# A change to a kernel

A Trainium2 kernel in raw Bass. Each change is traced through the code before it is run; then its result is given, and at the end why.

## The inputs

From the reference program:

~~~python
kernel_name = 'mk_gnn_preln_d2_gnn_r8_b4b69a'
~~~

The reference program's inputs, by name, type and shape:

~~~text
x: float32 [12500, 128]
src: int32 [200000]
dst: int32 [200000]
edge_type_460: int32 [200000]
L0_gnn_Wn_w: float32 [128, 128]
L0_gnn_Wn_b: float32 [128]
L0_gnn_Wg_w: float32 [128, 128]
L0_gnn_Wg_b: float32 [128]
L0_gnn_Wa_w: float32 [128, 128]
L0_gnn_Wa_b: float32 [128]
L1_gnn_emb_rel: float32 [460, 128]
L1_gnn_attn_fc_w: float32 [128, 384]
L1_gnn_attn_fc2_w: float32 [1, 128]
L1_gnn_loop_weight: float32 [128, 128]
~~~

## The kernel

This version passes the check below. Parts that the changes do not touch are left out, as marked.

~~~python
from contextlib import ExitStack
import concourse.bass as bass
from concourse import mybir
F32 = mybir.dt.float32
BF16 = mybir.dt.bfloat16
I32 = mybir.dt.int32
ALU = mybir.AluOpType
ACT = mybir.ActivationFunctionType
AX = mybir.AxisListType.X
P = 128
NODES, D = 12500, 128
EDGES = 200000
# ... lines 13 to 17 left out
BLOCKS = -(-(CHUNKS + TILES) // P)
ROWS = BLOCKS * P
ITEMS = ROWS
W = 4
# ... lines 22 to 33 left out
SRC_HI, SRC_LO, LANES = 13, 8, 8
G = 7
# ... lines 36 to 42 left out
STACK = 3 * HIGHS
PACK = 16384
S = 16
QUAD = 4
# ... lines 47 to 50 left out
def wait(eng, sem, value):
    if isinstance(value, int) and value <= 0:
        return
    eng.wait_ge(sem, value)
# ... lines 55 to 58 left out
class Core:
# ... lines 60 to 69 left out
    def sem(self, name):
        if self.cleared is not None:
            self.cleared.append(self.nc.alloc_semaphore(name=name))
            return self.cleared[-1]
        return self.ctx.enter_context(self.nc.semaphore(name))
# ... lines 75 to 80 left out
def bc(ap, shape):
    return ap.to_broadcast(shape)
def stage_constants(nc, k):
    with ExitStack() as ctx:
        c = Core(nc, ctx)
        zeroed, made = c.sem("c_zeroed"), c.sem("c_made")
# ... lines 87 to 102 left out
        def _(dve):
            dve.memset(k.ones[:], 1.0)
# ... lines 105 to 110 left out
def stage_load(nc, k, src, dst, typ):
    with ExitStack() as ctx:
# ... lines 113 to 120 left out
        ready, loaded, flat_in, fallen, counted = (
            c.sem("l_" + s) for s in ("ready", "loaded", "flat_in", "fallen", "counted"))
# ... lines 123 to 127 left out
        def _(sp):
            sp.dma_start(flat[:], dst.rearrange("(p j) -> p j", j=run)).then_inc(flat_in, 16)
            sp.wait_ge(ready, 4)
# ... lines 131 to 142 left out
        def _(dve):
            for n, pad in enumerate((PAD_NODE, PAD_NODE, 0)):
                dve.memset(k.raw[:, n, full, :], pad).then_inc(ready, 1)
            dve.memset(follower[:], NODES_P).then_inc(ready, 1)
# ... lines 147 to 156 left out
        def _(pe):
            pe.wait_ge(fallen, 4)
            pe.matmul(total[:, 0:1], k.ones[:], fell[:], start=True, stop=True).then_inc(counted, 1)
def stage_sort(nc, k):
    with ExitStack() as ctx:
# ... lines 162 to 179 left out
        for turn in range(2):
            with ExitStack() as inner:
                q = Core(nc, inner, clears=True)
                (rows_made, turned, taken, digits, hots, counted, link, ranked, placed, landed, loaded, read,
                 turns) = (q.sem(f"r{turn}_" + s) for s in (
                     "rows_made", "turned", "taken", "digits", "hots", "counted", "link", "ranked", "placed", "landed",
# ... lines 186 to 188 left out
                def _(dve):
# ... lines 190 to 193 left out
                    dve.wait_ge(taken, 3 * BLOCKS)
                    dve.tensor_scalar(digit_i[:], record[:, :, 1], 7 if turn else P - 1, None,
                                      ALU.arith_shift_right if turn else ALU.bitwise_and).then_inc(digits, 1)
# ... lines 197 to 231 left out
                def _(pe):
                    pe.wait_ge(rows_made, 1)
                    for m in range(3 * BLOCKS):
                        n, b = divmod(m, BLOCKS)
                        if m >= 2:
                            pe.wait_ge(taken, m - 1)
# ... lines 238 to 251 left out
                def _(act):
                    for m in range(3 * BLOCKS):
                        n, b = divmod(m, BLOCKS)
                        act.wait_ge(turned, m + 1)
                        act.copy(record[:, b * P:(b + 1) * P, n], psT[:, m % 2, 0:P]).then_inc(taken, 1)
# ... lines 257 to 272 left out
def stage_edges(nc, k, x):
    with ExitStack() as ctx:
# ... lines 275 to 279 left out
        turn = spare_rows[:, 3 * ROWS:6 * ROWS].rearrange("p (n b f) -> p n b f", n=3, b=BLOCKS)
# ... lines 281 to 300 left out
        x_in = [c.sem("e_x_in0"), c.sem("e_x_in1")]
        rated, cleared, tail_in, varied, rooted = (c.sem("e_" + n) for n in ("rated", "cleared", "tail_in", "varied", "rooted"))
# ... lines 303 to 306 left out
        link, packs, dsts, stored, counts, totalled, tiled, chunked, numbered, gathered = (
            c.sem("e_" + n) for n in ("link", "packs", "dsts", "stored", "counts", "totalled", "tiled", "chunked",
                                      "numbered", "gathered"))
        highs, locals_, lows, srcs, turns, done, copied, kept, tiles_out, tiles_in = (
            c.sem("e_" + n) for n in ("highs", "locals", "lows", "srcs", "turns", "done", "copied", "kept", "tiles_out",
# ... lines 312 to 340 left out
        def _(dve):
# ... lines 342 to 351 left out
            link_up(dve.tensor_tensor(below[:], bc(first_tile[:].unsqueeze(1), [P, TILES, BLOCKS]),
                                      bc(k.iota[:, 0:TILES].unsqueeze(2), [P, TILES, BLOCKS]), ALU.is_le))
# ... lines 354 to 359 left out
            link_up(dve.tensor_tensor(below2[:], bc(last[:].unsqueeze(1), [P, BLOCKS, TILES]),
                                      bc(item_no[:].unsqueeze(2), [P, BLOCKS, TILES]), ALU.is_le))
# ... lines 362 to 390 left out
            link_up(dve.tensor_tensor(turn[:, 2], item[:, 1], bc(tile_node[:].unsqueeze(2), [P, BLOCKS, P]),
# ... lines 392 to 394 left out
            dve.tensor_copy(highb[:, 1], turn[:, 2]).then_inc(locals_, 1)
            link_up(dve.tensor_scalar(digit[:, 1], packed[:], PACK - 1, None, ALU.bitwise_and))
            link_up(dve.tensor_copy(item[:, 0], digit[:, 1]))
            link_up(dve.tensor_scalar(mask[:], turn[:, 2], 0.0, None, ALU.is_ge))
            link_up(dve.scalar_tensor_tensor(mask[:], turn[:, 2], float(P), mask[:], ALU.is_lt, ALU.mult))
            wide = bc(spare[:].unsqueeze(1), [P, BLOCKS, P])
            link_up(dve.tensor_tensor(item[:, 0], item[:, 0], wide, ALU.subtract))
            link_up(dve.tensor_tensor(item[:, 0], item[:, 0], mask[:], ALU.mult))
            dve.tensor_tensor(turn[:, 1], item[:, 0], wide, ALU.add).then_inc(srcs, 1)
            link_up(dve.tensor_scalar(packed[:], packed[:], 14, None, ALU.arith_shift_right))
            link_up(dve.tensor_scalar(packed[:], packed[:], LOWS - 1, None, ALU.bitwise_and))
            dve.tensor_copy(turn[:, 0], packed[:]).then_inc(lows, 1)
# ... lines 407 to 410 left out
        def _(pe):
            pe.wait_ge(counts, 1)
            pe.matmul(totals[:, 0:TILES], k.ones[:], count[:], start=True, stop=True).then_inc(totalled, 1)
# ... lines 414 to 416 left out
            for q, (f, b0) in enumerate(quads):
# ... lines 418 to 423 left out
                for b in range(b0, min(b0 + 4, BLOCKS)):
                    mm = pe.transpose(turned[:, q % 6, b - b0, :], turn[:, f, b, :], k.ident[:])
                mm.then_inc(turns, 1)
        @block.scalar
        def _(act):
            act.wait_ge(k.zeroed, 1)
            act.dma_start(k.table_d[SPOTS:SPOTS + PG * ALIGN, :].rearrange("(q p j) d -> p q (j d)", p=P, j=2),
                          bc(k.zero[:].unsqueeze(1), [P, PG, 2 * WIDE])).then_inc(k.emptied, 16)
# ... lines 432 to 446 left out
            act.copy(tile_rows[:], totals[0:BLOCKS, P:2 * P]).then_inc(copied, 1)
# ... lines 448 to 451 left out
            for q, (f, b0) in enumerate(quads):
# ... lines 453 to 455 left out
                act.copy(place[:, b0 * P:(b0 + m) * P], turned[:, q % 6, 0:m, :]).then_inc(done, 1)
def stage_buckets(nc, k, w):
    with ExitStack() as ctx:
# ... lines 459 to 463 left out
        M = SRC_HI * LANES
# ... lines 465 to 494 left out
        link, hots, counted, summed, turned, copied, numbered, wts, bias_in, biased = (
            c.sem("b_" + n) for n in ("link", "hots", "counted", "summed", "turned", "copied", "numbered", "wts", "bias_in",
# ... lines 497 to 504 left out
        def _(dve):
# ... lines 506 to 525 left out
            link_up(dve.scalar_tensor_tensor(k.skip.rearrange("p (c b) -> p c b", b=BANKED),
                                             k.cols[:, 1].rearrange("p (c b) -> p c b", b=BANKED), float(NODES_P),
                                             bc(lane_row[:].unsqueeze(1), [P, ITEMS // BANKED, BANKED]), ALU.is_ge, ALU.mult))
# ... lines 529 to 536 left out
            dve.tensor_tensor(k.biases[:, 1], k.biases[:, 1], k.biases[:, 2], ALU.add).then_inc(biased, 1)
            dve.wait_ge(counted, 1)
            found = ps[0:M, 0:PARTS * SRC_LO * LANES].rearrange("p (v c) -> p v c", c=LANES)
            link_up(dve.tensor_tensor(lanes[0:M], found, bc(same_lane[0:M].unsqueeze(1), [M, PARTS * SRC_LO, LANES]), ALU.mult))
            link_up(dve.tensor_reduce(lane_sum[0:M], lanes[0:M], AX, ALU.add))
            for n in range(PARTS):
                link_up(dve.tensor_tensor(spread[0:M, n], bc(lane_sum[0:M, n * SRC_LO:(n + 1) * SRC_LO].unsqueeze(1), [M, SRC_HI, SRC_LO]),
                                          bc(same_hi[0:M].unsqueeze(2), [M, SRC_HI, SRC_LO]), ALU.mult))
# ... lines 545 to 556 left out
            for n in range(PARTS):
                link_up(dve.tensor_tensor(passed[:], bc(upto[:, n].unsqueeze(1), [P, PB, TILES]),
                                          bc(pair_no[:].unsqueeze(2), [P, PB, TILES]), ALU.is_le))
# ... lines 560 to 570 left out
        def _(pe):
            pe.wait_ge(hots, SRC_HI + SRC_LO)
            for j in range(CALLS):
                at = slice(j * LANES, (j + 1) * LANES)
                n, at_part = divmod(j, CALLS // PARTS)
                mm = pe.matmul(ps[0:M, n * SRC_LO * LANES:(n + 1) * SRC_LO * LANES], hi_hot[:, j].rearrange("p h c -> p (h c)"),
                               lo_hot[:, :, at], start=(at_part == 0), stop=(at_part == CALLS // PARTS - 1))
            mm.then_inc(counted, 1)
            pe.wait_ge(link, marks["spread"])
            pe.matmul(ps_total[:, 0:PARTS * SRC_HI * SRC_LO], k.ones[0:M], spread[0:M].rearrange("p r h v -> p (r h v)"),
                      start=True, stop=True).then_inc(summed, 1)
            pe.wait_ge(link, marks["tile"])
            pe.transpose(ps_tile[0:2 * PARTS * PB, 0:P], pair_rows[:].rearrange("p a r b -> p (a r b)"), k.ident[:]).then_inc(turned, 1)
        @block.scalar
        def _(act):
            act.wait_ge(turned, 1)
            act.copy(k.pair_lines, ps_tile[0:2 * PARTS * PB, 0:P]).then_inc(copied, 1)
        @block.sync
        def _(sp):
            for n, name in enumerate(("L0_gnn_Wa_w", "L0_gnn_Wn_w")):
                sp.dma_start(k.mix[:, n, :], w[name]).then_inc(wts, 16)
            for n, name in enumerate(("L0_gnn_Wa_b", "L0_gnn_Wn_b", "L0_gnn_Wg_b")):
                sp.dma_start(k.biases[:, n, :], w[name].partition_broadcast(P)).then_inc(bias_in, 16)
            sp.wait_ge(wts, 32)
def stage_messages0(nc, k, x):
    with ExitStack() as ctx:
        c = Core(nc, ctx)
        RING = 4
        wide = c.sb("m_wide", [P, RING, W * P], BF16)
        member = c.sb("m_member", [P, 2, W, P])
        BOTH = TILES + LOWS
        hot = c.sb("m_hot", [P, 2, W, BOTH], BF16)
        chosen = c.sb("m_chosen", [P, W, BOTH])
        spot = c.sb("m_spot", [P, W])
        place = c.sb("m_place", [P, RING, W], I32)
        rows = c.sb("m_rows", [P, RING, W, WIDE])
        high = c.sb("m_high", [STACK, RING, W * P], BF16)
        pick = c.sb("m_pick", [STACK, 2, W * P], BF16)
        back = c.sb("m_back", [P, RING, PG, 2 * WIDE])
        match = c.sb("m_match", [P, 2, 2 * PG, P])
        ps_rows = c.ps("m_ps_rows", [P, 2, W, D])
        ps_both = c.ps("m_ps_both", [P, 2, 512])
        both = ps_both[:, :, 0:W * BOTH].rearrange("p s (w t) -> p s w t", w=W)
        ps_count = c.ps("m_ps_count", [P, 512])
        ps_sum = c.ps("m_ps_sum", [P, 2, 512])
        ps_flip = c.ps("m_ps_flip", [P, FOUR, P])
        ps_mix = ps_sum[:].rearrange("p s (t n d) -> p (s t) n d", t=2, n=2)
        spare = k.rows[:].rearrange("p t d -> p (t d)")
        def fours(at, n):
            return spare[:, at * FOUR * D:(at + n) * FOUR * D].rearrange("p (s t d) -> p s t d", s=n, t=FOUR)
        xq, hidden, hiddenT, gate, pre = (fours(*a) for a in ((0, 4), (4, 4), (8, 2), (10, 2), (12, 4)))
# ... lines 622 to 629 stand in the diff
        chunks = back[:].rearrange("p r q (j d) -> p r (q j) d", j=2)
        wide_in = [c.sem(f"m_wide_in{r}") for r in range(RING)]
        members, hots, picks, ranked, read, spots, places, types, masked, summed, rowed, counted = (
            c.sem("m_" + s) for s in ("members", "hots", "picks", "ranked", "read", "spots", "places", "types", "masked",
                                      "summed", "rowed", "counted"))
        based = c.sem("m_based")
        landed = [c.sem(f"m_landed{r}") for r in range(RING)]
        turns = c.sem("m_turns")
        back_in = [c.sem(f"m_back_in{r}") for r in range(RING)]
        filled, distances, matches, extras, totals, added, emptied = (
            c.sem("m_" + s) for s in ("filled", "distances", "matches", "extras", "totals", "added", "emptied"))
        block = ctx.enter_context(nc.Block())
        GS = ITEMS // W
        STEPS = GS // RING
        PER = STEPS // PARTS
        assert STEPS * W * RING == ITEMS and PER * PARTS == STEPS
        LAG = PER + 1
        SUMS = STEPS
        LATE = STEPS - LAG
        MINE = 3
        x_rows = x[0:FULL4 * FOUR * P, :].rearrange("(g t p) d -> g p t d", p=P, t=FOUR)
        pre_rows = k.pre_d[0:FULL4 * FOUR * P, :].rearrange("(g t p) d -> g p t d", p=P, t=FOUR)
        pre_last = k.pre_d[FULL4 * FOUR * P:, :].rearrange("(t p) d -> p t d", p=P)
        dsts = k.item_dst_d.rearrange("(g t) e -> g (t e)", t=W)
        highs = k.item_high_d.rearrange("(g t) e -> g (t e)", t=W)
        def items(g):
            return bass.ds(g * W, W)
        def pairs(h):
            return bass.ds(h * PG, PG)
        tile_of = k.pair_row[0:1, 0].rearrange("a r p -> a (r p)")
        row_of = k.pair_row[0:1, 1].rearrange("a r (g q) -> a (r g) q", q=PG)
        LEAD = 4
        UP = FOURS - FULL4
        assert W == FOUR and TILES - FULL4 * FOUR == 2 and FOURS < RING * PER
        def some(q):
            return FOUR if not isinstance(q, int) or q < FULL4 else TILES - FULL4 * FOUR
        def there(q):
            return not isinstance(q, int) or 0 <= q < FOURS
        def nodes_of(q):
            return bass.ds(q * FOUR, some(q))
        def in_front(slot):
            for g in range(-LEAD, 0):
# ... lines 672 to 675 left out
        def _(sp):
            sp.wait_ge(k.emptied, 16)
            for end in load_numbers(nc, mybir.EngineType.SP, k.end_at[:], SPOTS - 2 * ALIGN):
                sp.dma_start(k.table_d[bass.ds(end, 2 * ALIGN), :].rearrange("(q p j) d -> p q (j d)", p=P, j=2),
                             bc(k.zero[:].unsqueeze(1), [P, 2, 2 * WIDE])).then_inc(ended, 16)
# ... lines 681 to 698 left out
            def keep(g, r, i):
                q = g
                if there(q):
                    sp.wait_ge(pres, q + 1)
                    t = some(q)
                    view = pre_rows if t == FOUR else pre_last
                    sp.dma_start(group(view, q) if t == FOUR else view, pre[:, r, 0:t]).then_inc(pre_out[r], 16)
            def zeros():
                sp.wait_ge(ended, 16 * PARTS)
                for a in range(POOLED, TILES, 14):
                    for end in load_numbers(nc, mybir.EngineType.SP, k.fill_at[0:1, a:a + 14], SPOTS - ALIGN):
                        sp.dma_start(k.table_d[bass.ds(end, ALIGN), :].rearrange("(p j) d -> p (j d)", j=2),
                                     k.zero[:]).then_inc(begun, 16)
# ... lines 712 to 738 left out
            sp.dma_start(k.pair_d.rearrange("(b p) -> b p", p=P), k.pair_lines).then_inc(rows_out, 16)
            sp.wait_ge(rows_out, 16)
            for n in range(2):
                sp.dma_start(k.pair_row[:, n], k.pair_d.rearrange("(a n r p) -> a n r p", a=1, n=2, r=PARTS)[:, n, :, 0:PAIRS]
                             ).then_inc(rows_in, 16)
            run(ENDED, CLEARS, 0, True, False)
            run(CLEARS, PER, 0, False, False)
            sp.wait_ge(rows_in, 32)
# ... lines 747 to 764 left out
        @block.vector
        def _(dve):
            def matrices(g, r, i):
                s = r % 2
                wait(dve, summed, g - 1)
                dve.wait_ge(wide_in[r], 32 * (i + 1))
                dve.tensor_scalar(member[:, s].rearrange("p w e -> p (w e)"), wide[:, r], k.iota_p[:, 0:1], None,
                                  ALU.is_equal).then_inc(members, 1)
                dve.tensor_tensor(hot[:, s, :, 0:TILES], bc(k.iota[:, 0:TILES].unsqueeze(1), [P, W, TILES]),
                                  bc(k.src_tile[:, items(g)].unsqueeze(2), [P, W, TILES]), ALU.is_equal).then_inc(hots, 1)
                dve.tensor_tensor(hot[:, s, :, TILES:], bc(k.iota[:, 0:LOWS].unsqueeze(1), [P, W, LOWS]),
                                  bc(k.cols[:, 0, items(g)].unsqueeze(2), [P, W, LOWS]), ALU.is_equal).then_inc(hots, 1)
                wait(dve, ranked, g - 1)
                dve.tensor_scalar(pick[:, s], high[:, r], k.type_row[:, 0:1], None, ALU.is_equal).then_inc(picks, 1)
            def results(g, r, i):
                s = r % 2
                dve.wait_ge(ranked, g + 1)
                wait(dve, types, g)
                dve.wait_ge(hots, 2 * g + 2)
                dve.tensor_tensor(chosen[:], hot[:, s], both[:, s], ALU.mult).then_inc(read, 1)
                dve.wait_ge(read, g + 1)
                dve.tensor_reduce(spot[:], chosen[:, :, 0:TILES], AX, ALU.add).then_inc(spots, 1)
                dve.tensor_reduce(k.z_type[:, items(g)], chosen[:, :, TILES:], AX, ALU.add).then_inc(types, 1)
                dve.wait_ge(spots, g + 1)
                wait(dve, landed[r], 16 * W * i)
                dve.tensor_tensor(place[:, r], spot[:], k.skip[:, items(g)], ALU.add).then_inc(places, 1)
            def move_on(g, s, n):
                dve.wait_ge(counted, g + 1)
                wait(dve, ranked, g)
                dve.tensor_tensor(k.base[:, 1 - s], k.base[:, s], ps_count[:, 0:TILES], ALU.add).then_inc(based, 1)
            def begin(n):
                wait(dve, based, RING * PER * n + n)
                dve.tensor_copy(k.base[:, 0], k.begin[:, n]).then_inc(based, 1)
            def choose(i, r):
                h = RING * i + r
                dve.wait_ge(back_in[r], 16 * (i + 1))
                wait(dve, totals, PG * (h - 1))
                dve.tensor_tensor(match[:, r % 2, 0:MINE], bc(chunks[:, r, 0:MINE, D].unsqueeze(2), [P, MINE, P]),
                                  bc(k.iota[:].unsqueeze(1), [P, MINE, P]), ALU.is_equal).then_inc(extras, 1)
            def add(h, s):
                tiles = load_numbers(nc, mybir.EngineType.DVE, tile_of[:, pairs(h)], TILES - 1)
                dve.wait_ge(totals, PG * (h + 1))
                for q in range(PG):
                    wait(dve, added, PG * h + q)
                    mine = k.rows[:, bass.ds(tiles[q], 1), :].squeeze(1)
# ... lines 810 to 823 stand in the diff
                    dve.wait_ge(opened, q + 1)
                    dve.tensor_tensor(k.u[:, nodes_of(q), :], hidden[:, r, 0:t], gate[:, r % 2, 0:t], ALU.mult).then_inc(ready, 1)
            def slot(g, r, i):
                weigh(g + 1, (r + 1) % RING)
                lean(g + 2, (r + 2) % RING, i + (r + 2) // RING)
            def step(i, n, sums, makes=False):
                for r in range(RING):
                    g = RING * i + r
                    matrices(g, r, i)
                    if makes:
                        slot(g, r, i)
                    h = RING * (i - LAG) + r
                    if sums:
                        choose(i - LAG, r)
                    if sums and not (isinstance(h, int) and h < 2):
                        add(h - 2, r % 2)
                    if not (isinstance(g, int) and g == 0):
                        results(g - 1, (r - 1) % RING, i if r else i - 1)
                    move_on(g, r % 2, n)
            dve.memset(x_last, 0.0).then_inc(blank, 1)
            begin(0)
            in_front(slot)
            step(0, 0, False, True)
            with dve.Fori(1, MADE + 1) as i:
                step(i, 0, False, True)
            for i in range(MADE + 1, ENDED):
                step(i, 0, False, True)
            with dve.Fori(ENDED, PER) as i:
                step(i, 0, False)
            for r in range(RING):
                dve.wait_ge(pre_out[r], 16 * len(range(r, FOURS, RING)))
            dve.wait_ge(ready, FOURS)
            dve.wait_ge(rows_out, 16)
            dve.memset(k.rows[:], 0.0).then_inc(emptied, 1)
            dve.wait_ge(emptied, 1)
            dve.wait_ge(rows_in, 32)
            for n in range(1, PARTS):
                begin(n)
                step(PER * n, n, n >= 2)
                if n == 1:
                    step(PER * n + 1, n, True)
                with dve.Fori(PER * n + 1 + (n == 1), PER * (n + 1)) as i:
                    step(i, n, True)
            results(GS - 1, RING - 1, STEPS - 1)
            dve.wait_ge(types, GS)
            dve.wait_ge(places, GS)
            dve.tensor_scalar(k.skip, k.skip, 1.0, LOW, ALU.min, ALU.mult).then_inc(masked, 1)
            dve.wait_ge(masked, 1)
            dve.tensor_tensor(k.z_type[:], k.skip, k.z_type[:], ALU.add).then_inc(masked, 1)
            with dve.Fori(LATE, SUMS) as i:
                for r in range(RING):
# ... lines 875 to 877 left out
            add(RING * SUMS - 1, 1)
        @block.tensor
        def _(pe):
            def count(g, s, n):
                pe.wait_ge(hots, 2 * g + 1)
                pe.wait_ge(based, g + n + 1)
                for t in range(W):
                    mm = pe.matmul(ps_count[:, 0:TILES], k.allb[:], hot[:, s, t, 0:TILES], start=(t == 0), stop=(t == W - 1))
                mm.then_inc(counted, 1)
            def before(g, s):
                rank = both[:, s, :, 0:TILES]
                pe.matmul(rank, k.ident[:], bc(k.base[:, s].unsqueeze(1), [P, W, TILES]), start=True, stop=False)
                for t in range(W - 1):
                    pe.matmul(rank[:, t + 1:W], k.allb[:], bc(hot[:, s, t, 0:TILES].unsqueeze(1), [P, W - 1 - t, TILES]),
                              start=False, stop=False)
                for t in range(W):
                    mm = pe.matmul(rank[:, t], k.upper[:], hot[:, s, t, 0:TILES], start=False, stop=(t == W - 1))
                mm.then_inc(ranked, 1)
            def product(g, s, makes):
                tiles = load_numbers(nc, mybir.EngineType.PE, k.tile_row[0:1, items(g)], TILES - 1)
                pe.wait_ge(members, g + 1)
                if makes:
                    pe.wait_ge(ready, min(g + 1, FOURS) if isinstance(g, int) else g + 1)
                wait(pe, rowed, g - 1)
                for t in range(W):
                    mm = pe.matmul(ps_rows[:, s, t, :], member[:, s, t, :],
                                   k.u[:, bass.ds(tiles[t], 1), :].squeeze(1), start=True, stop=True)
                mm.then_inc(summed, 1)
            def kinds(g, s):
                pe.wait_ge(picks, g + 1)
                wait(pe, read, g - 1)
                for t in range(W):
                    pe.matmul(both[:, s, t, TILES:], pick[:, s, t * P:(t + 1) * P], k.type_table[:], start=True, stop=True)
            def sum_up(h, r):
                pe.wait_ge(matches, h + 1)
                pe.wait_ge(extras, h + 1)
                wait(pe, added, PG * (h - 1))
                for q in range(PG):
                    for j in range(2):
                        mm = pe.matmul(total[:, r % 2, q], match[:, r % 2, 2 * q + j], chunks[:, r, 2 * q + j, 0:D],
                                       start=(j == 0), stop=(j == 1))
                    mm.then_inc(totals, 1)
            def mix(q, r):
# ... lines 921 to 928 stand in the diff
                    pe.wait_ge(scaled, q + 1)
                    wait(pe, taken, q)
                    for t in range(some(q)):
                        mm = pe.transpose(ps_flip[:, t, :], hidden[:, r, t, :], k.ident[:])
                    mm.then_inc(flipped, 1)
            def slot(g, r, i):
                mix(g + 2, (r + 2) % RING)
                flip(g + 3, (r + 3) % RING)
            def step(i, n, sums, makes=False):
                for r in range(RING):
                    g = RING * i + r
                    if makes:
                        slot(g, r, i)
                    count(g, r % 2, n)
                    product(g, r % 2, makes)
                    kinds(g, r % 2)
                    before(g, r % 2)
                    h = RING * (i - LAG) + r
                    if sums and not (isinstance(h, int) and h == 0):
                        sum_up(h - 1, (r - 1) % RING)
            in_front(slot)
            step(0, 0, False, True)
            with pe.Fori(1, MADE + 1) as i:
                step(i, 0, False, True)
            for i in range(MADE + 1, ENDED):
                step(i, 0, False, True)
            with pe.Fori(ENDED, PER) as i:
                step(i, 0, False)
            pe.wait_ge(pres, FOURS)
            for n in range(1, PARTS):
                step(PER * n, n, n >= 2)
                if n == 1:
                    step(PER * n + 1, n, True)
                with pe.Fori(PER * n + 1 + (n == 1), PER * (n + 1)) as i:
                    step(i, n, True)
            with pe.Fori(LATE, SUMS) as i:
                for r in range(RING):
                    sum_up(RING * i + r - 1, (r - 1) % RING)
            sum_up(RING * SUMS - 1, RING - 1)
        @block.scalar
        def _(act):
            def send(i, r):
                g = RING * i + r
                wait(act, landed[r], 16 * W * i)
                act.wait_ge(summed, g + 1)
                act.copy(rows[:, r, :, 0:D], ps_rows[:, r % 2])
                act.copy(rows[:, r, :, D], k.src_low[:, items(g)]).then_inc(rowed, 1)
            def choose(i, r, a):
                h = RING * i + r
                act.wait_ge(back_in[r], 16 * (i + 1))
                wait(act, totals, PG * (h - 1))
                for n in range(a, 2 * PG):
                    op = act.activation(match[:, r % 2, n], k.iota[:], ACT.Abs, scale=-1.0, bias=chunks[:, r, n, D:D + 1])
                op.then_inc(distances, 1)
                act.wait_ge(distances, h + 1)
                act.activation(match[:, r % 2, a:2 * PG], match[:, r % 2, a:2 * PG], ACT.Relu, scale=-1.0,
                               bias=k.ones[:, 0:1]).then_inc(matches, 1)
            def fetch_x(q, r):
                if there(q) and some(q) == FOUR:
                    wait(act, scaled, q - RING + 1)
                    act.dma_start(xq[:, r], group(x_rows, q)).then_inc(x_in[r], 16)
            def scale(q, r, turn):
                if there(q):
                    full = some(q) == FOUR
                    act.wait_ge(x_in[r] if full else last_in, 16 * (turn + 1) if full else 32)
                    wait(act, ready, q - RING + 1)
                    for t in range(some(q)):
                        at = bass.ds(q * FOUR + t, 1)
                        op = act.activation(hidden[:, r, t], xq[:, r, t] if full else x_last[:, t], ACT.Relu,
                                            scale=k.rate[:, 0, at], bias=k.rate[:, 1, at])
                    op.then_inc(scaled, 1)
            def take(q, r):
                if there(q):
                    act.wait_ge(flipped, q + 1)
                    wait(act, mixed, q - 1)
# ... lines 1004 to 1011 stand in the diff
                if sends:
                    send(i, r)
                opens(g + 2, (r + 2) % RING)
                fetch_x(g + 8, r)
            def step(i, sums, makes=False):
                for r in range(RING):
                    if makes:
                        slot(RING * i + r, r, i, True)
                    else:
                        send(i, r)
                    if sums:
                        choose(i - LAG, r, MINE)
            for q in range(RING):
                fetch_x(q, q)
            act.wait_ge(blank, 1)
            at = FULL4 * FOUR * P
            act.dma_start(x_last[:, 0], x[at:at + P, :]).then_inc(last_in, 16)
            act.dma_start(x_last[0:NODES - at - P, 1], x[at + P:NODES, :]).then_inc(last_in, 16)
            in_front(slot)
            step(0, False, True)
            with act.Fori(1, MADE + 1) as i:
                step(i, False, True)
            for i in range(MADE + 1, ENDED):
                step(i, False, True)
            with act.Fori(ENDED, PER) as i:
                step(i, False)
            for n in range(1, PARTS):
                step(PER * n, n >= 2)
                if n == 1:
                    step(PER * n + 1, True)
                with act.Fori(PER * n + 1 + (n == 1), PER * (n + 1)) as i:
                    step(i, True)
            with act.Fori(LATE, SUMS) as i:
                for r in range(RING):
                    choose(i, r, MINE)
        @block.gpsimd
        def _(pool):
            def step(i):
                for r in range(RING):
                    g = RING * i + r
                    pool.wait_ge(places, g + 1)
                    pool.wait_ge(rowed, g + 1)
                    pool.sem_inc(turns, 1)
                    for t in range(W):
                        pool.indirect_dma_start(k.table_d[:], bass.IndirectOffsetOnAxis(place[:, r, t:t + 1], 0),
                                                rows[:, r, t, :], None).then_inc(landed[r], 16)
            pool.wait_ge(ended, 16 * PARTS)
            for a in range(0, POOLED, 14):
                for end in load_numbers(nc, mybir.EngineType.Pool, k.fill_at[0:1, a:a + 14], SPOTS - ALIGN):
                    pool.dma_start(k.table_d[bass.ds(end, ALIGN), :].rearrange("(p j) d -> p (j d)", j=2), k.zero[:]
                                   ).then_inc(poured, 16)
            pool.wait_ge(poured, 16 * POOLED)
            pool.wait_ge(begun, 16 * (TILES - POOLED))
# ... lines 1065 to 1071 left out
def stage_weights1(nc, k, w):
    with ExitStack() as ctx:
# ... lines 1074 to 1086 left out
        loaded, prods, taken, zeroed = (c.sem("w_" + s) for s in ("loaded", "prods", "taken", "zeroed"))
# ... lines 1088 to 1099 left out
        def _(dve):
            dve.memset(emb[:, RELS // P, :], 0.0).then_inc(zeroed, 1)
            dve.wait_ge(prods, 1)
            dve.tensor_copy(vec[:], psv[:, 0:3]).then_inc(taken, 1)
            dve.wait_ge(loaded, 16 * 6)
            dve.tensor_copy(k.w1[:, D:D + 2], psv[:, 0:2]).then_inc(taken, 1)
            dve.wait_ge(prods, 2)
            by_low = pse[:].rearrange("p t c -> p (t c)")[:, 0:HIGHS * LOWS].rearrange("p (h l) -> p l h", l=LOWS)
            for part in range(3):
                dve.tensor_copy(embT[:, :, part, :], by_low).then_inc(taken, 1)
            dve.tensor_scalar(third[:, 1:2], k.iota_p[0:STACK], float(HIGHS), None, ALU.is_ge).then_inc(taken, 1)
            dve.tensor_scalar(third[:, 2:3], k.iota_p[0:STACK], float(2 * HIGHS), None, ALU.is_ge).then_inc(taken, 1)
            dve.wait_ge(taken, 7)
            dve.tensor_tensor(third[:, 0:1], third[:, 1:2], third[:, 2:3], ALU.add).then_inc(taken, 1)
            dve.tensor_tensor(third[:, 1:2], third[:, 1:2], third[:, 2:3], ALU.subtract).then_inc(taken, 1)
            dve.wait_ge(taken, 9)
            dve.scalar_tensor_tensor(k.type_row[:], third[:, 0:1], -float(HIGHS), k.iota_p[0:STACK], ALU.mult, ALU.add).then_inc(taken, 1)
            dve.wait_ge(taken, 10)
            dve.tensor_scalar(third[:, 0:1], third[:, 0:1], 0.0, None, ALU.is_equal).then_inc(taken, 1)
            dve.wait_ge(prods, 3)
            dve.tensor_copy(rel[:], psr[0:STACK, 0:LOWS]).then_inc(taken, 1)
            dve.wait_ge(taken, 12)
            split3(dve, taken, 12, rel_parts[:], rel_left[:], rel[:])
            dve.wait_ge(taken, 17)
            dve.tensor_scalar(k.type_table[:], rel_parts[:, 0, :], third[:, 0:1], None, ALU.mult).then_inc(taken, 1)
            for part in range(1, 3):
                dve.wait_ge(taken, 17 + part)
                dve.scalar_tensor_tensor(k.type_table[:], rel_parts[:, part, :], third[:, part:part + 1], k.type_table[:],
                                         ALU.mult, ALU.add).then_inc(taken, 1)
        @block.tensor
        def _(pe):
            pe.wait_ge(loaded, 16 * 6)
            for n in range(3):
                mm = pe.matmul(psv[:, n:n + 1], fc[:, n, :], fc2[:], start=True, stop=True)
            mm.then_inc(prods, 1)
            for t in range(RELTILES):
                mm = pe.transpose(pse[:, t, :], emb[:, t, :], k.ident[:])
            mm.then_inc(prods, 1)
            pe.wait_ge(taken, 5)
            for low in range(LOWS):
                mm = pe.matmul(psr[0:STACK, low:low + 1], embT[:, low].rearrange("p a h -> p (a h)"), vec[:, 2:3],
                               start=True, stop=True)
            mm.then_inc(prods, 1)
# ... lines 1143 to 1152 left out
def stage_nodes1(nc, k, x):
    with ExitStack() as ctx:
        c = Core(nc, ctx)
        xg = c.sb("p_x", [P, 2, G, D])
        pre = c.sb("p_pre", [P, 2, G, D])
# ... lines 1158 to 1166 left out
        x_in = [c.sem("p_x_in0"), c.sem("p_x_in1")]
        turned, copied, mult, prepared, gates, x1s, link, centred, squared, varied = (
            c.sem("p_" + s) for s in ("turned", "copied", "mult", "prepared", "gates", "x1s", "link", "centred",
                                      "squared", "varied"))
        noted, rooted, hs, turned2, copied2, looped, basics, taken = (
            c.sem("p_" + s) for s in ("noted", "rooted", "hs", "turned2", "copied2", "looped", "basics", "taken"))
        h_out = [c.sem("p_h_out0"), c.sem("p_h_out1")]
        b_out = [c.sem("p_b_out0"), c.sem("p_b_out1")]
# ... lines 1175 to 1178 left out
        tail_in = c.sem("p_tail_in")
        xv, prev, hv, bv = view(x[0:at_last, :]), view(k.pre_d), view(k.h1_d), view(k.basis_d)
        score_out = c.sem("p_score_out")
# ... lines 1182 to 1186 left out
        def wide(ap):
            return bc(ap.unsqueeze(2), [P, G, D])
# ... lines 1189 to 1198 left out
        def _(sp):
            def rows(g, s):
                wait(sp, x1s, g - 1)
                sp.dma_start(pre[:, s], group(prev, g)).then_inc(x_in[s], 16)
# ... lines 1203 to 1210 left out
            sp.dma_start(pre[:, 1], prev[GROUPS - 1]).then_inc(x_in[1], 16)
# ... lines 1212 to 1214 left out
        def _(dve):
            def prepare(g, s, i):
# ... lines 1217 to 1219 left out
                dve.tensor_tensor(act_in[:, s], psG[:, s, 0:G], pre[:, s], ALU.add).then_inc(prepared, 1)
# ... lines 1221 to 1246 left out
            def finish(g, s, i):
# ... lines 1248 to 1258 left out
                mv.then_inc(taken, 1)
# ... lines 1260 to 1271 left out
        def _(pe):
            def turn(g, s, i):
                wait(pe, copied, g)
                for t in range(G):
                    mm = pe.transpose(psT[:, t, :], k.rows[:, g * G + t, :], k.ident[:])
                mm.then_inc(turned, 1)
            def product(g, s, i):
                pe.wait_ge(copied, g + 1)
                wait(pe, prepared, g - 1)
                for t in range(G):
                    mm = pe.matmul(psG[:, s, t, :], aT[:, s, t, :], k.wg[:], start=True, stop=True)
                mm.then_inc(mult, 1)
            for g in range(GROUPS):
                turn(g, g % 2, g // 2)
# ... lines 1286 to 1288 left out
            def turn2(g, s, i):
                pe.wait_ge(hs, g + 1)
                wait(pe, copied2, g)
                for t in range(G):
                    mm = pe.transpose(psT[:, t, :], h[:, s, t, :], k.ident[:])
                mm.then_inc(turned2, 1)
            def product2(g, s, i):
                pe.wait_ge(copied2, g + 1)
                wait(pe, taken, g)
                for t in range(G):
                    at = (t % 3) * (D + 2)
                    mm = pe.matmul(psL[:, t // 3, at:at + D + 2], aT[:, s, t, :], k.w1[:], start=True, stop=True)
                mm.then_inc(looped, 1)
            in_pairs(pe, turn2, product2)
        @block.scalar
        def _(act):
            def copy(g, s, i):
                act.wait_ge(turned, g + 1)
                wait(act, mult, g - 1)
                act.copy(aT[:, s], psT[:, 0:G]).then_inc(copied, 1)
            def gate(g, s, i):
# ... lines 1310 to 1317 left out
            in_pairs(act, copy, gate)
# ... lines 1319 to 1321 left out
            def copy2(g, s, i):
# ... lines 1323 to 1326 left out
                act.copy(aT[:, s], psT[:, 0:G]).then_inc(copied2, 1)
            def store(g, s, i):
                act.wait_ge(basics, G * g + G)
                act.dma_start(group(bv, g), basis[:, s]).then_inc(b_out[s], 16)
                act.wait_ge(taken, g + 1)
                with nc.allow_non_contiguous_dma("a number beside each row"):
                    act.dma_start(group(hv, g)[:, :, D:D + 1], k.node_scores[:, 0, bass.ds(g * G, G)].unsqueeze(2)
# ... lines 1334 to 1339 left out
def stage_attention(nc, k):
    with ExitStack() as ctx:
        c = Core(nc, ctx, clears=True)
        RING, SLOTS, BANKS = 4, 8, 4
# ... lines 1344 to 1383 left out
        ones, emptied, tiles_in, hot, turned0, copied0, spread0, link = (
            c.sem("g_" + n) for n in ("ones", "emptied", "tiles_in", "hot", "turned0", "copied0", "spread0", "link"))
        wide_in = [c.sem("g_wide_in0"), c.sem("g_wide_in1")]
        row_in = [c.sem(f"g_row_in{r}") for r in range(RING)]
        places, minds, others, parted, turned, tabled, spread, topped, ran, owned = (
            c.sem("g_" + n) for n in ("places", "minds", "others", "parted", "turned", "tabled", "spread", "topped", "ran",
                                      "owned"))
        expanded, dropped, shrunk, weighed, weights, negated, distances, members, summed, added = (
            c.sem("g_" + n) for n in ("expanded", "dropped", "shrunk", "weighed", "weights", "negated", "distances",
                                      "members", "summed", "added"))
        turns = c.sem("g_turns")
# ... lines 1395 to 1414 left out
        def _(pool):
            pool.memset(rows[:, :, :, 0:1], 1.0).then_inc(ones, 1)
# ... lines 1417 to 1425 left out
        def _(dve):
            n = [0]
            def ready(op):
# ... lines 1429 to 1431 left out
            ready(dve.tensor_scalar(pick_at[:, 0], k.iota[0:3 * S, 0:S], 3.0, k.iota_p[0:3 * S, 0:1], ALU.mult, ALU.subtract))
            ready(dve.tensor_scalar(pick_at[:, 1], pick_at[:, 0], 0.0, None, ALU.is_le))
            ready(dve.tensor_scalar(pick_at[:, 2], pick_at[:, 0], -3.0, None, ALU.is_gt))
            ready(dve.tensor_tensor(pick_at[:, 0], pick_at[:, 1], pick_at[:, 2], ALU.mult))
            ready(dve.tensor_copy(pick[:], bc(pick_at[:, 0].unsqueeze(2), [3 * S, S, P])))
            ready(dve.memset(peak[:], 0.0))
            ready(dve.memset(low[:], LOW))
            dve.wait_ge(tiles_in, 16)
            ready(dve.tensor_copy(tile_b[:], tile_i[:]))
            dve.tensor_scalar(tile_hot[:], tile_b[0:TILES], k.iota_p[0:TILES, 0:1], None, ALU.is_equal).then_inc(hot, 1)
            ready(dve.tensor_tensor(gap[:, 1:], tile_b[:, 1:], tile_b[:, 0:ITEMS - 1], ALU.not_equal))
            ready(dve.memset(gap[:, 0:1], 1.0))
            ready(dve.tensor_scalar(gap[:], gap[:], LOW, None, ALU.mult))
            dve.memset(k.acc[:], 0.0).then_inc(emptied, 1)
            for a in range(0, ITEMS, 512):
                m = min(512, ITEMS - a)
                dve.wait_ge(spread0, a // 512 + 1)
                ready(dve.tensor_copy(own[:, a:a + m], ps[:, a // 512, 0:m]))
            ready(dve.tensor_copy(own_parts[:, :, 0], own[:]))
            ready(dve.tensor_tensor(tile_b[:], own[:], own_parts[:, :, 0], ALU.subtract))
            ready(dve.tensor_copy(own_parts[:, :, 1], tile_b[:]))
# ... lines 1453 to 1493 left out
            def weighs(g, r, i):
# ... lines 1495 to 1498 left out
                chain(g, 14, dve.tensor_tensor(score[:], edge[:, s, :, 0:2], bc(edge[:, s, :, 2:3], [P, S, 2]), ALU.add))
# ... lines 1500 to 1534 left out
        def _(pe):
# ... lines 1536 to 1541 left out
            pe.wait_ge(ones, 1)
            pe.wait_ge(owned, 1)
            def turn(g, r, i):
# ... lines 1545 to 1548 left out
            def values(g, r, i, q):
# ... lines 1550 to 1554 left out
                for t in range(QUAD):
                    mm = pe.matmul(ps_v[:, q % 2, t * P:(t + 1) * P], pick[:, QUAD * q + t], table[:, s],
                                   start=False, stop=(t == QUAD - 1))
                mm.then_inc(spread, 1)
            def expand(g, r, i):
# ... lines 1560 to 1563 left out
                for j in range(S):
                    mm = pe.matmul(ps_e[:, 6 * j:6 * (j + 1)], mine[:, s, j * P:(j + 1) * P], run_parts[:, s, j],
                                   start=True, stop=True)
                mm.then_inc(expanded, 1)
# ... lines 1568 to 1575 left out
            def one(g, r, i):
                then = not (isinstance(g, int) and g == 0)
                turn(g, r, i)
# ... lines 1579 to 1591 left out
        def _(act):
            act.wait_ge(turned0, 1)
            act.copy(scores_t[:], ps_t[0:TILES, 0:P]).then_inc(copied0, 1)
            def put(g, r):
                if not (isinstance(g, int) and g < RING):
                    act.wait_ge(summed, S * (g - RING + 1))
                act.copy(place[:, r], k.place_col[:, items(g)]).then_inc(places, 1)
# ... lines 1599 to 1605 left out
            def keep(g, r, i):
# ... lines 1607 to 1609 left out
                act.copy(table[:, s], ps_t[0:3 * S, 0:P]).then_inc(tabled, 1)
# ... lines 1611 to 1613 left out
                act.copy(run_parts[:, s, :, 3:6], own_parts[:, items(g), :]).then_inc(owned, 1)
# ... lines 1615 to 1652 left out
def stage_out(nc, k, out):
    with ExitStack() as ctx:
# ... lines 1655 to 1659 left out
        b_in = [c.sem("o_b_in0"), c.sem("o_b_in1")]
        r_out = [c.sem("o_r_out0"), c.sem("o_r_out1")]
        dens, means, sums = (c.sem("o_" + s) for s in ("dens", "means", "sums"))
# ... lines 1663 to 1675 left out
        def _(dve):
# ... lines 1677 to 1680 left out
            for g in range(GROUPS):
# ... lines 1682 to 1684 left out
                dve.tensor_tensor(mean[:], k.acc[:, g * G:(g + 1) * G, 1:D + 1],
                                  bc(den[:, 1, g * G:(g + 1) * G].unsqueeze(2), [P, G, D]), ALU.mult).then_inc(means, 1)
# ... lines 1687 to 1703 left out
def build(nc, x, src, dst, typ, w, out):
# ... lines 1705 to 1715 left out
    with ExitStack() as ctx:
# ... lines 1717 to 1720 left out
        k.ones = c.sb("ones", [P, P])
        k.identb = c.sb("identb", [P, P], BF16)
        k.zero = c.sb("zero", [P, 2 * WIDE])
        k.zeroed, k.emptied = (c.sem(n) for n in ("zeroed", "emptied"))
# ... lines 1725 to 1741 left out
        with ExitStack() as kept:
# ... lines 1743 to 1745 left out
            k.mix = spare[:, FREE + 2 * D:FREE + 4 * D].rearrange("p (n d) -> p n d", n=2)
            k.biases = spare[:, FREE + 4 * D:FREE + 7 * D].rearrange("p (n d) -> p n d", n=3)
# ... lines 1748 to 1788 left out
~~~

## The check

Each version is built for the chip and then run in the instruction-level simulator with its race detector on. The run must end, and the outputs must be finite and agree with the reference within bounds. A version can fail by a data race, a semaphore race, a deadlock, NaN or inf, wrong values, a read of memory that it has not written, or a refusal by the build. The simulator fills memory that was never written with NaN and refuses most reads of bytes that still belong to an earlier tile.

## Change 1, to the kernel above

~~~diff
--- before.py
+++ after.py
@@ -622,8 +622,8 @@
         x_last = spare[:, 16 * FOUR * D:16 * FOUR * D + 2 * D].rearrange("p (t d) -> p t d", t=2)
         x_in = [c.sem(f"m_x_in{r}") for r in range(4)]
         pre_out = [c.sem(f"m_pre_out{r}") for r in range(4)]
-        blank, last_in, scaled, flipped, taken, mixed, leaned, pres, opened, ready, begun, poured, ended, rows_out, rows_in = (
-            c.sem("m_" + n) for n in ("blank", "last_in", "scaled", "flipped", "taken", "mixed", "leaned", "pres", "opened",
+        blank, last_in, scaled, flipped, taken, mixed, pres, opened, ready, begun, poured, ended, rows_out, rows_in = (
+            c.sem("m_" + n) for n in ("blank", "last_in", "scaled", "flipped", "taken", "mixed", "pres", "opened",
                                       "ready", "begun", "poured", "ended", "rows_out", "rows_in"))
         POOLED = 42
         total = ps_sum[:, :, 0:PG * D].rearrange("p s (q d) -> p s q d", q=PG)
@@ -810,14 +810,10 @@
                     dve.tensor_tensor(mine, mine, total[:, s, q], ALU.add).then_inc(added, 1)
             def lean(q, r, turn):
                 if there(q):
-                    s, t = r % 2, some(q)
+                    t = some(q)
                     dve.wait_ge(mixed, q + 1)
-                    wait(dve, ready, q - 1)
-                    dve.tensor_tensor(gate[:, s, 0:t], ps_mix[:, 0:t, 0, :], bc(k.biases[:, 0].unsqueeze(1), [P, t, D]),
-                                      ALU.add).then_inc(leaned, 1)
                     wait(dve, pre_out[r], 16 * turn)
-                    dve.tensor_tensor(pre[:, r, 0:t], ps_mix[:, 0:t, 1, :], bc(k.biases[:, 1].unsqueeze(1), [P, t, D]),
-                                      ALU.add).then_inc(pres, 1)
+                    dve.tensor_copy(pre[:, r, 0:t], ps_mix[:, 0:t, 1, :]).then_inc(pres, 1)
             def weigh(q, r):
                 if there(q):
                     t = some(q)
@@ -921,8 +917,10 @@
                 if there(q):
                     pe.wait_ge(taken, q + 1)
                     wait(pe, pres, q)
+                    wait(pe, opened, q)
                     for t in range(some(q)):
-                        mm = pe.matmul(ps_mix[:, t], hiddenT[:, r % 2, t, :], k.mix[:], start=True, stop=True)
+                        pe.matmul(ps_mix[:, t], hiddenT[:, r % 2, t, :], k.mix[:], start=True, stop=False)
+                        mm = pe.matmul(ps_mix[:, t], k.ones[0:1, :], k.biases[0:1, 0:2], start=False, stop=True)
                     mm.then_inc(mixed, 1)
             def flip(q, r):
                 if there(q):
@@ -1004,8 +1002,9 @@
                     act.copy(hiddenT[:, r % 2, 0:some(q)], ps_flip[:, 0:some(q)]).then_inc(taken, 1)
             def opens(q, r):
                 if there(q):
-                    act.wait_ge(leaned, q + 1)
-                    act.activation(gate[:, r % 2, 0:some(q)], gate[:, r % 2, 0:some(q)], ACT.Sigmoid).then_inc(opened, 1)
+                    act.wait_ge(mixed, q + 1)
+                    wait(act, ready, q - 1)
+                    act.activation(gate[:, r % 2, 0:some(q)], ps_mix[:, 0:some(q), 0, :], ACT.Sigmoid).then_inc(opened, 1)
             def slot(g, r, i, sends=False):
                 scale(g + 4, r, i + 1)
                 take(g + 3, (r + 3) % RING)
~~~

### Trace

1. The diff, in order.
   - Semaphore list: `leaned` is gone; no name is added.
   - `lean` (DVE): the add that filled `gate[:, s, 0:t]` from `ps_mix[:, 0:t, 0, :]` is removed, with `wait(dve, ready, q - 1)`. The `pre` add becomes `dve.tensor_copy(pre[:, r, 0:t], ps_mix[:, 0:t, 1, :])`, incrementing `pres`.
   - `mix` (PE): adds `wait(pe, opened, q)` and, per t, a second matmul of `k.ones[0:1, :]` with `k.biases[0:1, 0:2]` that accumulates.
   - `opens` (ACT): waits `mixed, q + 1` and `ready, q - 1`, and applies Sigmoid straight from `ps_mix[:, 0:some(q), 0, :]` into `gate`.

2. Layout of `ps_mix`. `ps_sum` is `[P, 2, 512]` fp32, so two 2 KiB banks. The rearrangement gives `[P, 4, 2, 128]`: t=0 is columns 0-255 of bank 0, t=1 columns 256-511 of bank 0, and t=2 and t=3 are the same in bank 1. In each t, n=0 (gate half) and n=1 (pre half) lie side by side in one bank.

3. Does the bias matmul accumulate properly? For t=0, start=True clears bank 0's bits and writes columns 0-255; the bias matmul with start=False then adds on the same columns. For t=1, start=True clears the bank's bits again, but the t=0 group is already complete, and clearing touches bits only. The bias then adds on columns 256-511. Bank 1 repeats this. For the last q, `some(q)` is 2 and only bank 0 is written. Each group closes before the next opens, so sums survive.

4. Operands and values of the bias matmul. K=1, M=128, moving shape [1, 2, 128], which is 256 columns, matching `ps_mix[:, t]` and half a bank. Both operands start at partition 0. `k.ones` is memset to 1.0. `k.biases` is filled through `partition_broadcast(P)`, so row 0 has the same bias as each other row, and index 1 holds the sum of the second and third after `biased`. The product is 1 times bias on each output row, as the old adds gave. The old code already read `k.biases[:, 0]` and `[:, 1]` in this stage; PE's read of stage_buckets' DVE result depends on the stage boundary, whose lines are left out. PE's read of `k.mix`, loaded in the same earlier stage, relies on that same boundary.

5. Is `k.biases` overwritten before PE reads it? The only visible broad write is `dve.memset(k.rows[:], 0.0)`, after `dve.wait_ge(ready, FOURS)`. `ready` at FOURS needs every `opened`, which needs every `mixed`. All bias matmuls have finished by then.

6. Reuse of `gate[:, r % 2]`. `opens(q)` overwrites what `weigh(q-2)` reads. `ready >= q - 1` means weighs 0..q-2 are done. For q=0 and q=1 the wait is void, correctly. For q=2 it is 1, meaning weigh(0). `weigh(q)` still waits `opened, q+1`. This slot is ordered.

7. Reuse of `ps_mix` by PE. `mix(q)` must follow both readers of q-1: `pres >= q` covers DVE and `opened >= q` covers ACT. Later `total` writes into `ps_sum`: `sum_up` waits `extras`, incremented by DVE after its `wait_ge(ready, FOURS)`, so all ACT reads are over, and `pe.wait_ge(pres, FOURS)` covers the DVE reads.

8. Can the new waits form a cycle? Take slot g=4. PE `mix(6)` needs `opened >= 6`, thus `opens(5)`, the tail of ACT slot 3. That follows `send(3)`, which needs `summed >= 4`, from PE `product(3)`, issued before slot 4. `opens(5)` also needs `mixed >= 6` (PE slot 3) and `ready >= 4`, which is `weigh(3)` in DVE slot 2. `weigh(3)` needs `opened >= 4`, from `opens(3)` in ACT slot 1. Every edge goes backwards. For the first trips, `in_front` starts at g=-4; `opens(0)` comes at slot -2 and needs only `mixed >= 1`, from PE `mix(0)` at slot -2, whose `opened` wait of 0 is skipped. For the final q, FOURS-1, the same edges hold. No cycle appears.

9. Are the two readers of `ps_mix` ordered with each other? DVE `lean(q)` waits `mixed, q + 1` and `pre_out[r]`; ACT `opens(q)` waits `mixed, q + 1` and `ready, q - 1`. Take q=0. PE raises `mixed` to 1. DVE's `pre_out` wait is 16*0 or skipped; ACT's `ready` wait is -1, skipped. DVE then reads n=1 of t=0..3, banks 0 and 1, on all 128 partitions, while ACT reads n=0 of t=0..3 in the same banks and partitions. ACT does not wait on `pres`; DVE does not wait on `opened` until `weigh(q)`, which comes after `lean(q)` in its stream.

10. Does a middle trip order them some other way? For q=6: `mixed >= 7` follows `pres >= 6` and `opened >= 6`, so both engines have finished q=5 and both are released by the same increment. `ready >= 5` is `weigh(4)` in DVE slot 3, ahead of `lean(6)` in slot 4. ACT may thus start before, during or after `lean(6)`. In the old code ACT waited `leaned` and worked on SBUF `gate` only; DVE was the sole reader of `ps_mix`. The removed `leaned` edge was the one that kept ACT off this bank.

11. Does read against read matter? The bytes differ and neither writes, so an address-only rule would find no hazard. The Trainium skill's PSUM page states that ScalarE read with VectorE read on one bank and quadrant raises `PSUM_COLLISION`, even with disjoint columns, with mostly wrong data for the readers. Each access streams 4*128 = 512 elements per partition, so the overlap window is long. How the simulator's detector treats such a pair is not stated; the check runs with race detection, and this is a bank conflict that nothing orders.

12. Legality of the rest. An ACT read of fp32 PSUM into SBUF is allowed, and the DVE copy has a single PSUM input. `leaned` has no remaining printed user.

13. Weighing. Arithmetic, accumulation bits, slot reuse and progress all close. The one open fault is the unordered ACT and DVE access to the two `ps_sum` banks, first met at q=0 and repeated on each q. The forecast is a race report on a PSUM bank; the remaining chance of a pass is that the detector ignores two reads.

Verdict before the run: it fails with a data race (chance of passing: 36 in 100).

### Result

The version failed with a data race.

~~~text
PsumBankConflict: PSUM bank conflict (core 0): Activation READ(m_ps_sum) and the earlier DVE READ(m_ps_sum) both use PSUM bank 5, partitions 0-31, and nothing orders them: the earlier instruction is DVE instruction #259 and engine Activation is only synchronized with DVE instructions through #257.
Prior Instruction I-4095 : DVE TensorCopy wait:S[m_mixed]>=1 out=[dt.float32@sum_rows_set+6144:[[12544, 128], [1, 512]]] in=[dt.float32@m_ps_sum_set+128:[[1024, 128], [256, 4], [1, 128]]]  update:S[m_pres]++1
Current Instruction I-11135 : ACT Activation wait:S[m_mixed]>=1 out=[dt.float32@sum_rows_set+5120:[[12544, 128], [1, 512]]] in=[dt.float32@m_ps_sum_set:[[1024, 128], [256, 4], [1, 128]], 0, 1, 0] func=ActivationFunctionType.Sigmoid  update:S[m_opened]++1
~~~

## Trying a fix

Steps 9 to 11 found this fault: DVE instruction #259, the `pre` copy that raises `m_pres`, and the Sigmoid raising `m_opened` both wait only `m_mixed` >= 1 and read PSUM bank 5. A repair must make `opens(q)` wait for `lean(q)`, as `leaned` did.

~~~diff
--- before.py
+++ after.py
@@ -1004,4 +1004,5 @@
                 if there(q):
                     act.wait_ge(mixed, q + 1)
+                    act.wait_ge(pres, q + 1)
                     wait(act, ready, q - 1)
                     act.activation(gate[:, r % 2, 0:some(q)], ps_mix[:, 0:some(q), 0, :], ACT.Sigmoid).then_inc(opened, 1)
~~~

`pres` at q + 1 is raised by the copy itself, so the Sigmoid starts after that read, and `mix(q + 1)` waits for both readers. The new risk is a cycle through `pre_out[r]`, on which `lean(q)` waits. DVE already stopped there before the next `matrices`, and SP's printed `keep` waits only for `pres`, so SP likely needs no later ACT work, although its lines are partly left out. A second fault hidden in the bias matmul is the smaller remaining risk. Chance of passing: 88 in 100.

The patched version passed the check.

The pass confirms that `act.wait_ge(pres, q + 1)` removes the reported conflict and, in the simulator, makes no cycle; the forecast's argument about SP rested on left-out lines. The forecast's "must make `opens(q)` wait for `lean(q)`, as `leaned` did" is false twice: an order the other way round would also keep the two reads apart, and `leaned` was raised by the gate add alone, so the old Sigmoid did not wait for the `pre` add or for `pre_out[r]`. The patch cures the fault and keeps the change whole. It gives up the overlap of the copy with the Sigmoid, which now also sits behind the `pre_out[r]` wait in `lean`. The patched version was not run on a chip.

## Why change 1 failed

The deciding rule is in the message and in the Trainium skill's PSUM page: two engines may not use one bank and quadrant unordered, reads included. In the passing kernel DVE alone read `ps_mix`, and ACT worked on `gate` in SBUF. On a chip the same page reports `PSUM_COLLISION` and mostly wrong data for overlapping ACT and DVE reads, so a run would be harmed when they overlap. This kernel on a chip: not run.

The trace in hindsight. Step 9 decided it, with step 11's rule.

Step 10 is false in "The removed `leaned` edge was the one that kept ACT off this bank": ACT's old Sigmoid read and wrote `gate`, so its operands kept it off; `leaned` ordered `gate`. Step 11 is false in "Each access streams 4*128 = 512 elements": the last q has `some(q)` = 2, so 256.

The result settles step 11's doubt: the detector rejects two engines' unordered reads of one bank and quadrant. Steps 4 and 5 rested on left-out lines, the stage boundary and the value of `FREE`; the patched version's pass supports the bias matmul in the simulator only.

To carry over. When a change makes a second engine read or write a PSUM bank that another engine uses, check that every access by the other engines to the same bank and quadrant is ordered with it, even if both only read and their columns are disjoint.
